# A change to a kernel

A Trainium2 kernel in raw Bass. Each change is traced through the code before it is run; then its result is given, and at the end why.

## The inputs

From the reference program:

~~~python
kernel_name = 'mk_xattn_seq_d1_seqx_r4_9a088f'
~~~

The reference program's inputs, by name, type and shape:

~~~text
x: float32 [2, 1024, 256]
ctx_768: float32 [2, 64, 192]
L0_xattn_ln1_g: float32 [256]
L0_xattn_ln1_b: float32 [256]
L0_xattn_ln2_g: float32 [256]
L0_xattn_ln2_b: float32 [256]
L0_xattn_ln3_g: float32 [256]
L0_xattn_ln3_b: float32 [256]
L0_xattn_sa_wq: float32 [256, 1024]
L0_xattn_sa_wk: float32 [256, 1024]
L0_xattn_sa_wv: float32 [256, 1024]
L0_xattn_sa_wo: float32 [1024, 256]
L0_xattn_sa_bo: float32 [256]
L0_xattn_ca_wq: float32 [256, 1024]
L0_xattn_ca_wk: float32 [192, 1024]
L0_xattn_ca_wv: float32 [192, 1024]
L0_xattn_ca_wo: float32 [1024, 256]
L0_xattn_ca_bo: float32 [256]
L0_xattn_ff_w1: float32 [256, 2048]
L0_xattn_ff_b1: float32 [2048]
L0_xattn_ff_w2: float32 [1024, 256]
L0_xattn_ff_b2: float32 [256]
~~~

## The kernel

This version passes the check below. Parts that the changes do not touch are left out, as marked.

~~~python
from contextlib import ExitStack
import concourse.bass as bass
from concourse import mybir
F32 = mybir.dt.float32
F32R = mybir.dt.float32r
ALU = mybir.AluOpType
ACT = mybir.ActivationFunctionType
AX = mybir.AxisListType.X
ds = bass.ds
P = 128
BANK = 512
EPS = 1e-5
def build_block(nc, x, cond, ln1_g, ln1_b, ln2_g, ln2_b, ln3_g, ln3_b, sa_wq, sa_wk, sa_wv, sa_wo, sa_bo,
                ca_wq, ca_wk, ca_wv, ca_wo, ca_bo, ff_w1, ff_b1, ff_w2, ff_b2, out):
    B, S, D = x.shape
# ... lines 16 to 20 left out
    NP = NH // 2
    NT = S // P
    KD = D // P
    NF = FF // P
    UP = 4
    NU = NP * UP
    UT = 4
# ... lines 28 to 30 left out
    with ExitStack() as ctx:
        def sb(name, shape, dt=F32):
            return ctx.enter_context(nc.sbuf_tensor(name, shape, dt))
        def sem(name):
            return ctx.enter_context(nc.semaphore(name))
        X = sb("X", [P, NT, D])
        hT = [sb("hT_hi", [P, KD, S], F32R), sb("hT_lo", [P, KD, S], F32R)]
        PR = sb("PR", [P, 2, UT, S])
# ... lines 39 to 51 left out
        ident = sb("ident", [P, P])
        bias_row = sb("bias_row", [P, 3, D])
        gb = sb("gb", [P, 3, 2, KD])
# ... lines 55 to 58 left out
        st = sb("st", [P, NT, 6])
        mv = sb("mv", [P, NT, 2])
        sd = sb("sd", [P, NT])
        rs = sb("rs", [P, NT])
# ... lines 63 to 69 left out
        VW_d = nc.dram_tensor("scratch_vw", [2, B, P, NP, D], F32, kind="Internal").ap()
        V_d = nc.dram_tensor("scratch_v", [NH, P, NT, P], F32, kind="Internal").ap()
        SC = [ctx.enter_context(nc.psum_tensor(f"SC{i}", [P, 2 * BANK], F32)) for i in range(2)]
        TP = [ctx.enter_context(nc.psum_tensor(f"TP{i}", [P, BANK], F32)) for i in range(2)]
        PV = ctx.enter_context(nc.psum_tensor("PV", [P, BANK], F32))
        MISC = ctx.enter_context(nc.psum_tensor("MISC", [P, BANK], F32))
        prf = PR[:, :, :, :].rearrange("p a b n -> p (a b) n")
        z = PR[:, 0, 0:2, :].rearrange("p a n -> p (a n)").rearrange("p (t d) -> p t d", d=D)
        h32 = PR[:, 0, 2:4, :]
        wk_a, wk_b, wv_a, wv_b = prf[:, 0, :], prf[0:DC - P, 1, :], prf[:, 2, :], prf[0:DC - P, 3, :]
        kblk = prf[:, 4:6, :].rearrange("p a n -> p (a n)").rearrange("p (n b c) -> p n b c", n=NP, b=B)
        vblk = prf[:, 6:8, :].rearrange("p a n -> p (a n)").rearrange("p (n b c) -> p n b c", n=NP, b=B)
# ... lines 82 to 96 stand in the diff
        m_m = sem("m_m"); m_vw = sem("m_vw")
        waited = sem("waited")
        p_id = sem("p_id"); p_blk = sem("p_blk")
        p_w = sem("p_w"); p_wo = [sem("p_wo0"), sem("p_wo1")]; p_f = sem("p_f"); p_wh = sem("p_wh")
        p_xb = sem("p_xb"); p_cn = sem("p_cn")
        s_pre = sem("s_pre"); d_pre = sem("d_pre"); a_pre = sem("a_pre")
        d_st = sem("d_st"); d_mv = sem("d_mv"); a_sd = sem("a_sd"); d_rs = sem("d_rs"); d_z = sem("d_z")
        s_tr = sem("s_tr"); d_h = sem("d_h"); a_hh = sem("a_hh"); d_hl = sem("d_hl")
        s_sc = sem("s_sc"); d_max = sem("d_max"); a_exp = sem("a_exp"); d_rd = sem("d_rd")
        s_pt = sem("s_pt"); a_ph = sem("a_ph"); d_pl = sem("d_pl"); s_pv = sem("s_pv")
        a_oh = sem("a_oh"); d_ol = sem("d_ol"); s_op = sem("s_op"); d_x = sem("d_x")
        s_qkv = sem("s_qkv"); a_qkv = sem("a_qkv"); d_qkv = sem("d_qkv")
        p_wv = sem("p_wv"); s_v = sem("s_v"); a_v = sem("a_v"); d_v = sem("d_v"); m_vst = [sem(f"m_vst{i}") for i in range(4)]
        s_cs = sem("s_cs"); d_cm = sem("d_cm"); d_cs = sem("d_cs"); a_ce = sem("a_ce")
        d_csum = sem("d_csum"); d_cr = sem("d_cr"); s_ct = sem("s_ct"); a_ch = sem("a_ch"); d_cl = sem("d_cl")
        s_co = sem("s_co"); d_cx = sem("d_cx")
        s_ff = sem("s_ff"); a_g = sem("a_g"); d_u = sem("d_u"); a_uh = sem("a_uh"); d_ul = sem("d_ul")
        s_w2 = sem("s_w2"); d_fx = sem("d_fx")
# ... lines 115 to 118 left out
        def wait_apart(eng, signal, value):
            eng.wait_ge(signal, value)
            eng.sem_inc(waited, 1)
        block = ctx.enter_context(nc.Block())
        @block.sync
        def _(sp):
            def move(to, of, signal):
                sp.dma_start(to.bitcast(F32), of.bitcast(F32)).then_inc(signal, 16)
            def load_w(p):
                for m, w in enumerate((sa_wq, sa_wk)):
                    sp.dma_start(w_raw[:, m, :, :], w.rearrange("(k p) n -> p k n", p=P)[:, :, ds(p * P, P)])\
                      .then_inc(m_w, 16)
            def load_wo(h, p):
                for half in range(2):
                    sp.dma_start(wo_raw[h][64 * half:64 * half + 64, :], sa_wo[ds(p * P + 64 * h, 64), :])\
                      .then_inc(m_wo[h], 16)
            def place_q(h, half, signal):
                r, cols = slice(64 * h, 64 * h + 64), slice(half * BANK, (half + 1) * BANK)
                move(QKS[0:64, 3 * h, cols], QKT[r, 0, cols], signal)
                move(QKS[64:128, 3 * h, cols], QKT[r, 1, cols], signal)
            def place_k(h):
                r = slice(64 * h, 64 * h + 64)
                move(QKS[0:64, 3 * h + 1:3 * h + 3, :], QKT[r, 2:4, :], m_qk[h])
                move(QKS[64:128, 3 * h + 1:3 * h + 3, :], QKT[r, 2:4, :], m_qk[h])
# ... lines 143 to 148 stand in the diff
            sp.dma_start(X[:, :, :], ca_wo.rearrange("(n p) d -> p n d", p=P)).then_inc(m_cao, 16)
            for i, v in enumerate((sa_bo, ca_bo, ff_b2)):
                sp.dma_start(bias_row[:, i, :], v.rearrange("(a n) -> a n", a=1).broadcast_to([P, D])).then_inc(m_cst, 16)
            with nc.allow_non_contiguous_dma(reason="small vectors by feature"):
                for i, (g_, b_) in enumerate(((ln1_g, ln1_b), (ln2_g, ln2_b), (ln3_g, ln3_b))):
                    sp.dma_start(gb[:, i, 0, :], g_.rearrange("(k p) -> p k", p=P)).then_inc(m_cst, 16)
                    sp.dma_start(gb[:, i, 1, :], b_.rearrange("(k p) -> p k", p=P)).then_inc(m_cst, 16)
                sp.dma_start(b1[:, :], ff_b1.rearrange("(k p) -> p k", p=P)).then_inc(m_cst, 16)
            sp.wait_ge(s_pre, 3)
            sp.dma_start(caq, ca_wq.rearrange("(k p) n -> p k n", p=P)).then_inc(m_caq, 16)
            load_w(0)
            load_wo(0, 0)
# ... lines 161 to 166 stand in the diff
                        for bb in range(B):
                            move(M_d[l, bb, :, i // 4, 256 * (i % 4):256 * (i % 4) + 256]
                                 .rearrange("p (n c) -> p n c", n=2), src[:, bb], m_scr[i % NPT])
# ... lines 170 to 178 stand in the diff
                        wait_apart(sp, p_w, g + 2)
                        load_w_next(p)
                    if not first:
                        wait_apart(sp, s_pv, NT * U0)
                        load_v(1, p)
                    wait_apart(sp, p_wo[1], g + 1)
                    load_wo_next(1, p)
                    wait_apart(sp, p_wo[0], g + 1)
# ... lines 187 to 189 left out
                    wait_apart(sp, d_qkv, NQ * (g + 1) + 3)
                    wait_apart(sp, s_sc, UT * (U0 + 2))
                    place_k(0)
                    place_q(0, 0, m_qk[0])
                    wait_apart(sp, d_qkv, NQ * (g + 1) + 4)
                    place_q(0, 1, m_q1[0])
                    wait_apart(sp, s_sc, UT * (U0 + 4))
# ... lines 197 to 199 left out
                    wait_apart(sp, s_pv, NT * (U0 + 2))
# ... lines 201 to 207 left out
                wait_apart(sp, d_qkv, NQ * (b * NP) + NQ)
# ... lines 209 to 211 left out
                for i in range(NV):
                    wait_apart(sp, d_v, b * NV + i + 1)
                    move(V_d[8 * (i % 2):8 * (i % 2) + 8, :, i // 2, :].rearrange("h p c -> p h c"), vstage[i % 4], m_vst[i % 4])
                for i in range(4):
                    wait_apart(sp, m_vst[i], 16 * (NV // 4) * (b + 1))
# ... lines 217 to 221 left out
                wait_apart(sp, p_w, b * NP + 1)
                load_w(1)
                moves(0, True, False)
                with sp.Fori(1, NP - 2) as p:
# ... lines 226 to 228 left out
                for i in range(NPT):
                    sp.wait_ge(m_scr[i], 64 * (16 // NPT))
                for h in range(2):
                    wait_apart(sp, m_qk[h], 64 * (b + 1) * NP)
                    wait_apart(sp, m_q1[h], 32 * (b + 1) * NP)
                for l in range(2):
                    move(Mx[l], M_d[l, ds(b, 1)].rearrange("a p k n -> p (a k) n"), m_m)
# ... lines 236 to 246 stand in the diff
                nc.gpsimd.tensor_copy(hi, raw).then_inc(p_wh, 1)
                pool.wait_ge(p_wh, count)
                return nc.gpsimd.tensor_tensor(lo, raw, hi.bitcast(F32), ALU.subtract)
            nc.gpsimd.memset(ident[:, :], 0.0).then_inc(p_id, 1)
            pool.wait_ge(p_id, 1)
            nc.gpsimd.affine_select(out=ident[:, :], in_=ident[:, :], compare_op=ALU.not_equal, fill=1.0,
# ... lines 253 to 257 left out
            def load_chunk(c):
                stage = f_raw[:, c % 2, :]
                if c < 4:
                    dma = pool.dma_start(stage, sa_wv[P * (c // 2):P * (c // 2 + 1), BANK * (c % 2):BANK * (c % 2 + 1)])
                elif c < 12:
                    k, n = (c - 4) // 4, (c - 4) % 4
                    dma = pool.dma_start(stage, ff_w1[P * k:P * (k + 1), BANK * n:BANK * (n + 1)])
                else:
                    dma = pool.dma_start(stage.rearrange("p (f d) -> p f d", d=D),
                                         ff_w2[2 * P * (c - 12):2 * P * (c - 11), :].rearrange("(f p) d -> p f d", p=P))
                dma.then_inc(m_f[c % 2], 16)
            def chunk(l, c):
                if c < 4:
                    return WV[l][:, c // 2, BANK * (c % 2):BANK * (c % 2 + 1)]
                if c < 12:
                    return W1[l][:, (c - 4) // 4, BANK * ((c - 4) % 4):BANK * ((c - 4) % 4 + 1)]
                return W2[l][:, 2 * (c - 12):2 * (c - 11), :].rearrange("p f d -> p (f d)")
            load_chunk(0)
            for c in range(CHUNKS):
# ... lines 277 to 280 left out
                pool.wait_ge(m_f[c % 2], 16 * (c // 2 + 1))
                done = split(f_raw[:, c % 2, :], chunk(0, c), chunk(1, c), 2 + c)
# ... lines 283 to 294 stand in the diff
                    if not (isinstance(p, int) and p == 0):
                        wait_apart(pool, s_op, 2 * UP * g - 4 * (1 - h))
                    else:
                        wait_apart(pool, d_z, NT * (3 * b + 1))
                    split(wo_raw[h][:, :], wo_s[h][0][:, :], wo_s[h][1][:, :], count).then_inc(p_wo[h], 1)
                def split_w(p, count):
                    g = b * NP + p
                    pool.wait_ge(m_w, 32 * (g + 1))
                    wait_apart(pool, s_qkv, NQ * g)
# ... lines 304 to 310 stand in the diff
                with pool.Fori(1, NP - 1) as p:
                    split_wo(0, p, base + 3 * p + 1)
                    split_w(p + 1, base + 3 * p + 2)
                    split_wo(1, p, base + 3 * p + 3)
                split_wo(0, NP - 1, base + 3 * (NP - 1) + 1)
                split_wo(1, NP - 1, base + 3 * (NP - 1) + 2)
# ... lines 317 to 330 stand in the diff
                        .then_inc(m_f[c % 2], 16)
                    wait_apart(pool, m_f[c % 2], 16 * (CHUNKS // 2 + 2 * b + c // 2 + 1))
                    split(f_raw[:, c % 2, :], chunk(0, c), chunk(1, c), base + 3 * NP + 1 + c).then_inc(p_f, 1)
        @block.tensor
        def _(pe):
            mm = nc.tensor.matmul
            pe.wait_ge(p_id, 2)
            pe.wait_ge(m_cnd, 16)
            nc.tensor.transpose(MISC[:, 0:P], cnd[:, 0:P], ident[:, :])
            nc.tensor.transpose(MISC[0:DC - P, P:2 * P], cnd[:, P:DC], ident[:, :]).then_inc(s_pre, 1)
            pe.wait_ge(d_pre, 1)
            pe.wait_ge(m_kv, 64)
            for m, (wa, wb) in enumerate(((wk_a, wk_b), (wv_a, wv_b))):
                for q in range(2):
                    for n in range(4 * q, 4 * q + 4):
                        o = SC[m][:, n * P:(n + 1) * P]
                        mm(o, wa[:, n * P:(n + 1) * P], cndT[:, 0, :], start=True, stop=False)
                        last = mm(o, wb[:, n * P:(n + 1) * P], cndT[0:DC - P, 1, :], start=False, stop=True)
                    last.then_inc(s_pre, 1)
            pe.wait_ge(m_caq, 16)
            for i in range(4):
                bank = (TP[0], TP[1], PV, MISC)[i]
                for n in (2 * i, 2 * i + 1):
                    for k in range(KD):
                        c = (n % 2) * D + k * P
                        last = nc.tensor.transpose(bank[:, c:c + P], caq[:, k, n * P:(n + 1) * P], ident[:, :])
                last.then_inc(s_pre, 1)
            pe.wait_ge(d_pre, 9)
            for i in range(16):
                bank = SC[i // 2 % 2][:, BANK * (i % 2):BANK * (i % 2 + 1)]
# ... lines 361 to 364 left out
                for a in range(2):
                    o = bank[:, 256 * a:256 * a + 256]
                    if i < 8:
                        k, n = i // 4, 2 * (i % 4) + a
                        last = mm(o, wqT[:, n, k * P:(k + 1) * P], kblk[:, n, :, :], start=True, stop=True)
# ... lines 370 to 382 stand in the diff
                    kind, half = PROJ[n]
                    m = "qk".index(kind)
                    for c, (l, r) in enumerate(TERMS):
                        for k in range(KD):
                            last = mm(bank[:, :], w_s[l][:, m, k, :], hT[r][:, k, half * BANK:(half + 1) * BANK],
                                      start=(c == 0 and k == 0), stop=(c == 2 and k == KD - 1))
                    last.then_inc(s_qkv, 1)
                def scores(tau):
                    h, qt = tau // 8 % 2, tau % 8
                    for half in range(2):
                        for l in range(2):
                            last = mm(SC[tau % 2][:, half * BANK:(half + 1) * BANK], QKS[:, 3 * h, qt * P:(qt + 1) * P],
                                      QKS[:, 3 * h + 1 + l, half * BANK:(half + 1) * BANK], start=(l == 0), stop=(l == 1))
                    last.then_inc(s_sc, 1)
                def attend(U, s, j):
                    h = s // 2
                    pe.wait_ge(d_pl, NT * U + j + 1)
                    for l in range(2):
                        last = mm(PV[:, :], VS[h][:, j, :], PT[l][:, j % NPT, :], start=(j == 0 and l == 0),
                                  stop=(j == NT - 1 and l == 1))
                    last.then_inc(s_pv, 1)
                def project_out(U, h, k):
                    for i in (2 * k, 2 * k + 1):
                        for c, (l, r) in enumerate(TERMS):
# ... lines 407 to 413 stand in the diff
                    project(n, (MISC, PV, TP[0], TP[1])[n])
                pe.wait_ge(p_f, 4 + b * CHUNKS)
                for i in range(NV):
                    bank = (SC[0][:, 0:BANK], SC[0][:, BANK:2 * BANK], SC[1][:, 0:BANK], SC[1][:, BANK:2 * BANK])[i % 4]
                    if i >= 4:
                        pe.wait_ge(d_v, b * NV + i - 3)
                    for c, (l, r) in enumerate(TERMS):
                        for k in range(KD):
                            last = mm(bank, hT[l][:, k, i // 2 * P:(i // 2 + 1) * P], WV[r][:, k, i % 2 * BANK:(i % 2 + 1) * BANK],
# ... lines 423 to 426 left out
                for tau in range(6):
                    if tau == 4:
                        pe.wait_ge(m_q1[0], 32 * (b * NP + 1))
                    if tau >= 2:
                        pe.wait_ge(a_exp, UT * NU * b + tau - 1)
                    scores(tau)
                def pair(p, first, last):
                    g, U0 = b * NP + p, b * NU + p * UP
                    for s in range(UP):
                        U = U0 + s
                        for jj in range(NT // 2):
                            if jj == 0:
                                pe.wait_ge(a_exp, UT * U + UT)
                            for j in (2 * jj, 2 * jj + 1):
                                if not (first and s == 0 and j < 2):
                                    pe.wait_ge(d_pl, NT * U + j - 1)
# ... lines 443 to 449 left out
                            if jj == 1:
                                if s % 2 == 0:
                                    pe.wait_ge(m_v[s // 2], 16 * (g + 1))
                                if not (first and s == 0):
                                    pe.wait_ge(d_ol, U)
# ... lines 455 to 465 left out
                            if jj in (0, 3) and s < 2 and not last:
# ... lines 467 to 469 left out
                                if n in (0, 1, 3) and not (first and s == 0):
                                    pe.wait_ge(d_x, 2 * U - 2 * (n == 0))
                                elif n > 0:
                                    pe.wait_ge(d_qkv, NQ * (g + 1) + n)
                                project(n, MISC)
                            if jj in (1, 2) and not (first and s == 0):
                                if jj == 1:
# ... lines 477 to 480 left out
                                    else:
                                        pe.wait_ge(d_x, 2 * U - 2)
                                else:
                                    pe.wait_ge(d_x, 2 * U - 1)
                                project_out(U - 1, (s - 1) % UP // 2, jj - 1)
                pair(0, True, False)
                with pe.Fori(1, NP - 1) as p:
                    pair(p, False, False)
                pair(NP - 1, False, True)
# ... lines 490 to 504 stand in the diff
                        for half in range(2):
                            for c, (l, r) in enumerate(TERMS):
                                for k in range(KD):
                                    last = mm(SC[t % 2][:, half * BANK:(half + 1) * BANK], hT[l][:, k, t * P:(t + 1) * P],
                                              Mx[r][:, k, half * BANK:(half + 1) * BANK],
                                              start=(c == 0 and k == 0), stop=(c == 2 and k == KD - 1))
                        last.then_inc(s_cs, 1)
                    if 2 <= t < NT + 2:
                        pe.wait_ge(p_cn, C - 1)
                        for k in range(2):
                            if t > 2:
                                pe.wait_ge(d_cl, 2 * (C - 2) + k - 1)
                            for i in range(4):
                                last = nc.tensor.transpose(TP[k][:, i * P:(i + 1) * P],
                                                           E[(t - 2) % 4][:, (4 * k + i) * P:(4 * k + i + 1) * P], ident[:, :])
                            last.then_inc(s_ct, 1)
                    if t >= 3:
                        if t == 3:
                            pe.wait_ge(m_vw, 32 * (b + 1))
                        if t >= 5:
                            pe.wait_ge(d_cx, C - 4)
                        pe.wait_ge(d_cl, 2 * (C - 3) + 2)
                        for n in range(NP):
                            for c, (l, r) in enumerate(TERMS):
                                last = mm((PV, MISC)[(t - 3) % 2][:, 0:D],
# ... lines 530 to 537 stand in the diff
                    for i in range(4):
                        bank = ((TP[0], TP[1]), (PV, MISC))[r][i // 2]
                        for c, (l, m) in enumerate(TERMS):
                            last = mm(bank[:, D * (i % 2):D * (i % 2) + D], PT[l][:, f % NPT, i * P:(i + 1) * P],
                                      W2[m][:, f, :], start=(f == 0 and c == 0 and i % 2 == 0),
# ... lines 543 to 550 stand in the diff
                            for part, col in enumerate((FF + f * P, f * P)):
                                for c, (l, m) in enumerate(TERMS):
                                    for k in range(KD):
                                        last = mm(SC[f % 2][:, part * BANK:(part + 1) * BANK], W1[l][:, k, col:col + P],
                                                  hT[m][:, k, r * BANK:(r + 1) * BANK],
# ... lines 556 to 560 left out
        def _(act):
            for i in range(16):
                bank = SC[i // 2 % 2][:, BANK * (i % 2):BANK * (i % 2 + 1)]
                act.wait_ge(s_pre, 10 + i)
                if i >= NPT:
                    act.wait_ge(m_scr[i % NPT], 64 * (i // NPT))
                nc.scalar.copy(PT[0][:, i % NPT, :], bank).then_inc(a_pre, 1)
# ... lines 568 to 579 stand in the diff
                    act.wait_ge(s_qkv, NQ * g + n + 1)
                    nc.scalar.mul(QKT[:, 2 * "qk".index(kind), half * BANK:(half + 1) * BANK], bank[:, :],
                                  SCALE if kind == "q" else 1.0).then_inc(a_qkv, 1)
                def exp(U0, tau):
                    u = tau // UT
                    act.wait_ge(d_max, UT * U0 + tau + 1)
                    nc.scalar.activation(PR[:, u % 2, tau % UT, :], SC[tau % 2][:, :], ACT.Exp,
                                         bias=nmax[:, tau % 4:tau % 4 + 1],
                                         accum_out=den[:, u % 2, tau % UT:tau % UT + 1]).then_inc(a_exp, 1)
                def split_out(U, first):
                    act.wait_ge(s_pv, NT * U + NT)
# ... lines 591 to 597 stand in the diff
                    act.wait_ge(s_v, b * NV + i + 1)
                    if i >= 4:
                        act.wait_ge(m_vst[i % 4], 16 * (b * (NV // 4) + i // 4))
# ... lines 601 to 606 stand in the diff
                    g, U0 = b * NP + p, b * NU + p * UP
                    for s in range(UP):
                        U = U0 + s
                        for jj in range(NT // 2):
                            if not last and ((s < 2 and jj == 1) or (1 <= s < 3 and jj == 0)):
                                n = 2 * s - 1 + jj
# ... lines 613 to 616 left out
                                split_qkv(g + 1, n, MISC)
                            for j in (2 * jj, 2 * jj + 1):
                                act.wait_ge(s_pt, NT * U + j + 1)
                                if not (first and s == 0 and j < NPT):
                                    act.wait_ge(s_pv, NT * U + j - NPT + 1)
                                nc.scalar.copy(PT[0][:, j % NPT, :], TP[j % 2][:, :]).then_inc(a_ph, 1)
                            if jj == 0 and not (first and s == 0):
                                split_out(U - 1, first and s == 1)
                            tau = UT * s + 5 + jj
                            if not (last and tau >= 16):
                                if jj == 3:
                                    act.wait_ge(d_rd, U + 1)
                                exp(U0, tau)
                pair(0, True, False)
# ... lines 631 to 650 stand in the diff
                        if f < NF:
                            act.wait_ge(s_ff, F + 1)
                            if r or f >= 2:
                                act.wait_ge(d_u, F - 1)
                            nc.scalar.activation(G[f % 2], SC[f % 2][:, 0:BANK], ACT.Gelu,
                                                 bias=b1[:, NF + f:NF + f + 1]).then_inc(a_g, 1)
                        if f >= 1:
                            act.wait_ge(d_u, F)
# ... lines 659 to 664 stand in the diff
            sub = ALU.subtract
            dve.wait_ge(s_pre, 1)
            V.tensor_copy(cndT[:, 0, :], MISC[:, 0:P])
            V.tensor_copy(cndT[0:DC - P, 1, :], MISC[0:DC - P, P:2 * P]).then_inc(d_pre, 1)
            dve.wait_ge(p_blk, 2)
            for m, blk in enumerate((kblk, vblk)):
                for q in range(2):
                    dve.wait_ge(s_pre, 2 + 2 * m + q)
                    for h in range(2):
                        rows = slice(64 * h, 64 * h + 64)
                        src = SC[m][rows, q * BANK:(q + 1) * BANK].rearrange("p (n b c) -> p n b c", n=4, b=B)
                        last = V.tensor_scalar(blk[rows, 4 * q:4 * q + 4, :, 64 * h:64 * h + 64], src,
                                               (SCALE, 1.0)[m], None, ALU.mult)
                    last.then_inc(d_pre, 1)
            for i in range(4):
                dve.wait_ge(s_pre, 6 + i)
                V.tensor_copy(wqT[:, 2 * i:2 * i + 2, :].rearrange("p n c -> p (n c)"),
                              (TP[0], TP[1], PV, MISC)[i][:, :]).then_inc(d_pre, 1)
            for i in range(16):
                bank = SC[i // 2 % 2][:, BANK * (i % 2):BANK * (i % 2 + 1)]
# ... lines 685 to 712 stand in the diff
                    m, cols = 2 * "qk".index(kind), slice(half * BANK, (half + 1) * BANK)
                    V.scalar_tensor_tensor(QKT[:, m + 1, cols], bank[:, :], SCALE if kind == "q" else 1.0,
                                           QKT[:, m, cols].bitcast(F32), ALU.mult, sub).then_inc(d_qkv, 1)
                def rowmax(U0, tau, fresh):
# ... lines 717 to 719 left out
                    V.tensor_reduce(nmax[:, tau % 4:tau % 4 + 1], SC[tau % 2][:, :], AX, ALU.max, negate=True).then_inc(d_max, 1)
                def split_out(U):
                    dve.wait_ge(a_oh, U + 1)
                    V.tensor_tensor(OT[1][:, :], PV[:, :], OT[0][:, :].bitcast(F32), sub).then_inc(d_ol, 1)
                def add_out(U, s, k):
                    dve.wait_ge(s_op, 2 * U + k + 1)
                    for i in (2 * k, 2 * k + 1):
                        t = UT * (s % 2) + i
                        last = V.scalar_tensor_tensor(X[:, t, :], MISC[:, D * (i % 2):D * (i % 2) + D],
                                                      rden[:, s % 2, i:i + 1], X[:, t, :], ALU.mult, ALU.add)
# ... lines 730 to 736 stand in the diff
                    dve.wait_ge(a_v, b * NV + i + 1)
                    V.tensor_tensor(vstage[i % 4][:, :, DH:P],
                                    SC[i % 4 // 2][:, BANK * (i % 2):BANK * (i % 2 + 1)].rearrange("p (h d) -> p h d", d=DH),
# ... lines 740 to 746 stand in the diff
                        U = U0 + s
                        for jj in range(NT // 2):
                            if not last and ((s < 2 and jj == 1) or (1 <= s < 3 and jj == 0)):
                                split_qkv(g + 1, 2 * s - 1 + jj, MISC)
                            if jj >= 2 and not (first and s == 0):
                                add_out(U - 1, (s - 1) % UP, jj - 2)
                            for j in (2 * jj, 2 * jj + 1):
                                dve.wait_ge(a_ph, NT * U + j + 1)
                                V.tensor_tensor(PT[1][:, j % NPT, :], TP[j % 2][:, :], PT[0][:, j % NPT, :].bitcast(F32),
                                                sub).then_inc(d_pl, 1)
                            if jj == 0:
                                if not (first and s == 0):
                                    split_out(U - 1)
                                dve.wait_ge(a_exp, UT * U + UT)
                                if not (first and s < 2):
                                    dve.wait_ge(d_x, 2 * U - 2)
                                V.reciprocal(rden[:, s % 2, :], den[:, s % 2, :]).then_inc(d_rd, 1)
# ... lines 764 to 779 stand in the diff
                        ps3 = SC[t % 2][:, :].rearrange("p (h k) -> p h k", k=T)
                        bc = lambda v: v[:, t % 2, :].rearrange("p (h a) -> p h a", a=1).to_broadcast([P, NH, T])
                        dve.wait_ge(s_cs, C + 1)
                        V.tensor_reduce(cmax[:, t % 2, :], ps3, AX, ALU.max).then_inc(d_cm, 1)
                        dve.wait_ge(d_cm, C + 1)
# ... lines 785 to 790 stand in the diff
                                        AX, ALU.add).then_inc(d_csum, 1)
                        dve.wait_ge(d_csum, C)
                        if t >= 3:
                            dve.wait_ge(p_cn, C - 2)
                        V.reciprocal(crec[:, (t - 1) % 2, :], csum[:, (t - 1) % 2, :]).then_inc(d_cr, 1)
                    if 2 <= t < NT + 2:
                        for k in range(2):
# ... lines 798 to 809 stand in the diff
                        if f < NF:
                            dve.wait_ge(a_g, F + 1)
                            if r or f >= 2:
                                dve.wait_ge(d_ul, F - 1)
                            V.scalar_tensor_tensor(U32[f % 2], SC[f % 2][:, BANK:2 * BANK], b1[:, f:f + 1], G[f % 2],
                                                   ALU.add, ALU.mult).then_inc(d_u, 1)
                        if f >= 1:
# ... lines 817 to 822 stand in the diff
                        V.tensor_tensor(xs, ((TP[0], TP[1]), (PV, MISC))[r][i][:, :], xs, ALU.add).then_inc(d_fx, 1)
_INS = ['x', 'ctx_768'] + ['L0_xattn_' + n for n in (
# ... lines 825 to 845 left out
~~~

## The check

Each version is built for the chip and then run in the instruction-level simulator with its race detector on. The run must end, and the outputs must be finite and agree with the reference within bounds. A version can fail by a data race, a semaphore race, a deadlock, NaN or inf, wrong values, a read of memory that it has not written, or a refusal by the build. The simulator fills memory that was never written with NaN and refuses most reads of bytes that still belong to an earlier tile.

## Change 1, to the kernel above

~~~diff
--- before.py
+++ after.py
@@ -82,15 +82,17 @@
         caq = prf[:, 0:2, :]
         wqT = prf[:, 2:4, :].rearrange("p a n -> p (a n)").rearrange("p (n c) -> p n c", c=D)
         E = [PR[:, 1, i, :] for i in range(4)]
-        G = [PR[:, 0, i, 0:BANK] for i in range(2)]
-        U32 = [PR[:, 0, 2 + i, 0:BANK] for i in range(2)]
+        G = [PR[:, 1, 2, i * BANK:(i + 1) * BANK] for i in range(2)]
+        U32 = [PR[:, 1, 3, i * BANK:(i + 1) * BANK] for i in range(2)]
+        XN = PR[:, 1, 0:2, :].rearrange("p a n -> p (a n)").rearrange("p (t d) -> p t d", d=D)
+        HB = [[SC[0][:, 0:BANK], SC[0][:, BANK:2 * BANK]], [PV[:, :], MISC[:, :]]]
         WV = [WV_hi, QKS[:, 4:6, :]]
         vstage = [VS[0][:, :, :], VS[1][:, :, :], VX[:, :, :], QKS[:, 3, :].rearrange("p (k c) -> p k c", c=P)]
         NV = 2 * NT
         Mx = [QKT[:, 0:2, :], QKT[:, 2:4, :]]
         vwf = QKS[:, 0:4, :].rearrange("p a n -> p (a n)").rearrange("p (l n d) -> p l n d", l=2, d=D)
         VWx = [vwf[:, 0], vwf[:, 1]]
-        m_x = sem("m_x"); m_out = sem("m_out"); m_cst = sem("m_cst"); m_cnd = sem("m_cnd")
+        m_x = sem("m_x"); x_free = sem("x_free"); m_out = sem("m_out"); m_cst = sem("m_cst"); m_cnd = sem("m_cnd")
         m_kv = sem("m_kv"); m_caq = sem("m_caq"); m_cao = sem("m_cao"); m_scr = [sem(f"m_scr{i}") for i in range(4)]
         m_w = sem("m_w"); m_wo = [sem("m_wo0"), sem("m_wo1")]; m_f = [sem("m_f0"), sem("m_f1")]
         m_qk = [sem("m_qk0"), sem("m_qk1")]; m_q1 = [sem("m_q10"), sem("m_q11")]; m_v = [sem("m_v0"), sem("m_v1")]
@@ -143,6 +145,8 @@
             def load_v(h, p):
                 move(VS[h][:, :, :], V_d[ds(2 * p + h, 1)].rearrange("a p k c -> p (a k) c"), m_v[h])
             cw = lambda w: (w[0:P, :], w[P:DC, :])
+            def load_x(b):
+                sp.dma_start(XN, x[ds(b, 1), :, :].rearrange("a (t p) d -> p (a t) d", p=P)).then_inc(m_x, 16)
             sp.dma_start(cnd[:, :], cond.rearrange("b t c -> (b t) c")).then_inc(m_cnd, 16)
             for dst, src in ((wk_a, cw(ca_wk)[0]), (wk_b, cw(ca_wk)[1]), (wv_a, cw(ca_wv)[0]), (wv_b, cw(ca_wv)[1])):
                 sp.dma_start(dst, src).then_inc(m_kv, 16)
@@ -161,6 +165,8 @@
             load_wo(1, 0)
             for i in range(16):
                 sp.wait_ge(d_pre, 10 + i)
+                if i == 7:
+                    load_x(0)
                 for l in range(2):
                     if i < 8:
                         src = PT[l][:, i % NPT, :].rearrange("p (n b c) -> p b n c", n=2, b=B)
@@ -170,9 +176,9 @@
                     else:
                         for bb in range(B):
                             move(VW_d[l, bb, :, i - 8, :], PT[l][:, i % NPT, 256 * bb:256 * bb + 256], m_scr[i % NPT])
+            sp.wait_ge(s_pre, 25)
+            sp.sem_inc(x_free, 1)
             with sp.Fori(0, B) as b:
-                sp.wait_ge(s_pre, 25)
-                sp.dma_start(X[:, :, :], x[ds(b, 1), :, :].rearrange("a (t p) d -> p (a t) d", p=P)).then_inc(m_x, 16)
                 def moves(p, first, last):
                     g, U0 = b * NP + p, b * NU + p * UP
                     if not last:
@@ -236,11 +242,15 @@
                 wait_apart(sp, s_sc, UT * NU * (b + 1))
                 for l in range(2):
                     move(VWx[l], VW_d[l, ds(b, 1)].rearrange("a p n d -> p (a n) d"), m_vw)
+                wait_apart(sp, s_ct, 2 * NT * (b + 1))
+                load_x(1 - b)
                 for r in range(2):
                     wait_apart(sp, d_fx, 2 * (2 * b + r + 1))
                     sp.dma_start(out[ds(b, 1), 512 * r:512 * r + 512, :].rearrange("a (t p) d -> p (a t) d", p=P),
                                  X[:, 4 * r:4 * r + 4, :]).then_inc(m_out, 16)
                 wait_apart(sp, m_out, 32 * (b + 1))
+                sp.sem_inc(x_free, 1)
+                wait_apart(sp, m_x, 16 * (b + 2))
         @block.gpsimd
         def _(pool):
             def split(raw, hi, lo, count):
@@ -283,12 +293,14 @@
                 done.then_inc(p_f, 1)
             NW0 = 1 + CHUNKS
             with pool.Fori(0, B) as b:
-                def add_bias(i):
-                    pool.wait_ge(d_z, NT * (3 * b + i + 1))
+                def add_bias(i, r):
+                    pool.wait_ge(d_z, NT * (3 * b + i) + 4 * r + 4)
                     if i == 0:
                         pool.wait_ge(m_cst, 16 * 10)
-                    nc.gpsimd.tensor_tensor(X[:, :, :], X[:, :, :],
-                                            bias_row[:, i:i + 1, :].to_broadcast([P, NT, D]), ALU.add).then_inc(p_xb, 1)
+                        pool.wait_ge(x_free, b + 1)
+                    rows = slice(4 * r, 4 * r + 4)
+                    nc.gpsimd.tensor_tensor(X[:, rows, :], (XN if i == 0 else X)[:, rows, :],
+                                            bias_row[:, i:i + 1, :].to_broadcast([P, 4, D]), ALU.add).then_inc(p_xb, 1)
                 def split_wo(h, p, count):
                     g = b * NP + p
                     pool.wait_ge(m_wo[h], 32 * (g + 1))
@@ -304,7 +316,8 @@
                     split(w_raw[:, :, :, :], w_s[0][:, :, :, :], w_s[1][:, :, :, :], count).then_inc(p_w, 1)
                 per_b = 3 * NP + 4
                 base = NW0 + b * per_b
-                add_bias(0)
+                add_bias(0, 0)
+                add_bias(0, 1)
                 split_wo(0, 0, base + 1)
                 split_w(1, base + 2)
                 split_wo(1, 0, base + 3)
@@ -317,14 +330,17 @@
                 pool.wait_ge(m_w, 32 * ((b + 1) * NP + 1))
                 wait_apart(pool, s_qkv, NQ * (b + 1) * NP)
                 split(w_raw[:, :, :, :], w_s[0][:, :, :, :], w_s[1][:, :, :, :], base + 3 * NP).then_inc(p_w, 1)
-                add_bias(1)
+                add_bias(1, 0)
                 for t in range(NT):
                     C = b * NT + t
                     pool.wait_ge(d_cr, C + 1)
                     e3 = E[t % 4].rearrange("p (h k) -> p h k", k=T)
                     nc.gpsimd.tensor_tensor(e3, e3, crec[:, t % 2, :].rearrange("p (h a) -> p h a", a=1)
                                             .to_broadcast([P, NH, T]), ALU.mult).then_inc(p_cn, 1)
-                add_bias(2)
+                    if t == 2:
+                        add_bias(1, 1)
+                add_bias(2, 0)
+                add_bias(2, 1)
                 wait_apart(pool, s_co, NT * (b + 1))
                 for c in range(4):
                     pool.dma_start(f_raw[:, c % 2, :], sa_wv[P * (c // 2):P * (c // 2 + 1), BANK * (c % 2):BANK * (c % 2 + 1)])\
@@ -370,13 +386,12 @@
                     else:
                         last = mm(o, vblk[:, i - 8, a, :], X[:, i - 8, :], start=True, stop=True)
                 last.then_inc(s_pre, 1)
-            def transpose_h(L):
-                for n in range(4):
-                    r, k = n // 2, n % 2
-                    pe.wait_ge(d_z, NT * L + 4 * r + 4)
+            def transpose_h(L, r):
+                pe.wait_ge(d_z, NT * L + 4 * r + 4)
+                for k in range(2):
                     for i in range(4):
-                        last = nc.tensor.transpose(SC[r][:, k * BANK + i * P:k * BANK + (i + 1) * P],
-                                                   z[:, 4 * r + i, k * P:(k + 1) * P], ident[:, :])
+                        last = nc.tensor.transpose(HB[r][k][:, i * P:(i + 1) * P], z[:, 4 * r + i, k * P:(k + 1) * P],
+                                                   ident[:, :])
                     last.then_inc(s_tr, 1)
             with pe.Fori(0, B) as b:
                 def project(n, bank):
@@ -407,7 +422,8 @@
                             last = mm(MISC[:, D * (i % 2):D * (i % 2) + D], OT[l][:, i * P:(i + 1) * P],
                                       wo_s[h][r][:, :], start=(c == 0), stop=(c == 2))
                     last.then_inc(s_op, 1)
-                transpose_h(3 * b)
+                for r in range(2):
+                    transpose_h(3 * b, r)
                 pe.wait_ge(d_hl, 4 * (3 * b) + 4)
                 pe.wait_ge(p_w, b * NP + 1)
                 for n in range(NQ):
@@ -490,15 +506,23 @@
                 UE = (b + 1) * NU
                 for j in (NT - 2, NT - 1):
                     attend(UE - 1, 3, j)
+                transpose_h(3 * b + 1, 0)
                 pe.wait_ge(d_ol, UE)
                 for k in range(2):
                     pe.wait_ge(d_x, 2 * UE - 2 + k)
                     project_out(UE - 1, 1, k)
-                transpose_h(3 * b + 1)
-                pe.wait_ge(d_hl, 4 * (3 * b + 1) + 4)
+                L2, L3 = 3 * b + 1, 3 * b + 2
                 pe.wait_ge(m_m, 32 * (b + 1))
                 for t in range(NT + 3):
                     C = b * NT + t
+                    if t == 2:
+                        transpose_h(L2, 1)
+                    if t == 3:
+                        pe.wait_ge(d_h, 4 * L2 + 4)
+                    if t in (0, NT // 2):
+                        pe.wait_ge(d_hl, 4 * L2 + (2 if t == 0 else 4))
+                    if t == NT + 2:
+                        transpose_h(L3, 0)
                     if t < NT:
                         if t >= 2:
                             pe.wait_ge(d_cs, C - 1)
@@ -530,8 +554,6 @@
                                           PT[l][:, (2 * (t - 3) + n // 4) % NPT, (n % 4) * P:(n % 4 + 1) * P], VWx[r][:, n, :],
                                           start=(n == 0 and c == 0), stop=(n == NP - 1 and c == 2))
                         last.then_inc(s_co, 1)
-                transpose_h(3 * b + 2)
-                pe.wait_ge(d_hl, 4 * (3 * b + 2) + 4)
                 pe.wait_ge(p_f, CHUNKS)
                 def ff_down(F, r, f):
                     pe.wait_ge(d_ul, F + 1)
@@ -543,8 +565,11 @@
                                       stop=(f == NF - 1 and c == 2), skip_group_check=True)
                     last.then_inc(s_w2, 1)
                 for r in range(2):
+                    pe.wait_ge(d_hl, 4 * L3 + 2 * r + 2)
                     for f in range(NF + 2):
                         F = b * 2 * NF + r * NF + f
+                        if r == 0 and f == 2:
+                            transpose_h(L3, 1)
                         if f < NF:
                             if r or f >= 2:
                                 pe.wait_ge(d_u, F - 1)
@@ -568,12 +593,13 @@
             for i in range(NPT):
                 act.wait_ge(m_scr[i], 64 * (16 // NPT))
             with act.Fori(0, B) as b:
-                def norm(L):
-                    act.wait_ge(d_mv, NT * (L + 1))
-                    nc.scalar.activation(sd[:, :], mv[:, :, 1], ACT.Sqrt, bias=EPS).then_inc(a_sd, 1)
-                    for n in range(4):
-                        r, k = n // 2, n % 2
-                        act.wait_ge(d_h, 4 * L + n + 1)
+                def root(L, r):
+                    act.wait_ge(d_mv, NT * L + 4 * r + 4)
+                    nc.scalar.activation(sd[:, 4 * r:4 * r + 4], mv[:, 4 * r:4 * r + 4, 1], ACT.Sqrt, bias=EPS)\
+                        .then_inc(a_sd, 1)
+                def split_h(L, r):
+                    for k in range(2):
+                        act.wait_ge(d_h, 4 * L + 2 * r + k + 1)
                         nc.scalar.copy(hT[0][:, k, r * BANK:(r + 1) * BANK], h32[:, k, r * BANK:(r + 1) * BANK]).then_inc(a_hh, 1)
                 def split_qkv(g, n, bank):
                     kind, half = PROJ[n]
@@ -591,7 +617,9 @@
                     if not first:
                         act.wait_ge(s_op, 2 * U)
                     nc.scalar.copy(OT[0][:, :], PV[:, :]).then_inc(a_oh, 1)
-                norm(3 * b)
+                for step in (root, split_h):
+                    for r in range(2):
+                        step(3 * b, r)
                 for n in range(NQ):
                     split_qkv(b * NP, n, (MISC, PV, TP[0], TP[1])[n])
                 for i in range(NV):
@@ -601,6 +629,7 @@
                     nc.scalar.copy(vstage[i % 4][:, :, 0:DH],
                                    SC[i % 4 // 2][:, BANK * (i % 2):BANK * (i % 2 + 1)].rearrange("p (h d) -> p h d", d=DH))\
                         .then_inc(a_v, 1)
+                act.wait_ge(p_xb, 6 * b + 2)
                 for tau in range(5):
                     exp(b * NU, tau)
                 def pair(p, first, last):
@@ -631,20 +660,29 @@
                 with act.Fori(1, NP - 1) as p:
                     pair(p, False, False)
                 pair(NP - 1, False, True)
+                L2, L3 = 3 * b + 1, 3 * b + 2
+                root(L2, 0)
                 split_out((b + 1) * NU - 1, False)
-                norm(3 * b + 1)
-                for t in range(NT + 2):
+                split_h(L2, 0)
+                root(L2, 1)
+                for t in range(NT + 3):
                     C = b * NT + t
                     if t < NT:
                         act.wait_ge(d_cs, C + 1)
                         nc.scalar.activation(E[t % 4], E[t % 4], ACT.Exp).then_inc(a_ce, 1)
-                    if t >= 2:
+                    if t == 1:
+                        split_h(L2, 1)
+                    if t == NT + 1:
+                        root(L3, 0)
+                    if t == NT + 2:
+                        split_h(L3, 0)
+                    if 2 <= t < NT + 2:
                         for k in range(2):
                             act.wait_ge(s_ct, 2 * (C - 2) + k + 1)
                             if t >= 4:
                                 act.wait_ge(s_co, C - 3)
                             nc.scalar.copy(PT[0][:, (2 * (t - 2) + k) % NPT, :], TP[k][:, :]).then_inc(a_ch, 1)
-                norm(3 * b + 2)
+                root(L3, 1)
                 for r in range(2):
                     for f in range(NF + 1):
                         F = b * 2 * NF + r * NF + f
@@ -659,6 +697,8 @@
                             if r or f - 1 >= NPT:
                                 act.wait_ge(s_w2, F - NPT)
                             nc.scalar.copy(PT[0][:, (f - 1) % NPT, :], U32[(f - 1) % 2]).then_inc(a_uh, 1)
+                        if r == 0 and f == 1:
+                            split_h(L3, 1)
         @block.vector
         def _(dve):
             V = nc.vector
@@ -685,28 +725,29 @@
                 dve.wait_ge(a_pre, i + 1)
                 V.tensor_tensor(PT[1][:, i % NPT, :], bank, PT[0][:, i % NPT, :].bitcast(F32), sub).then_inc(d_pre, 1)
             with dve.Fori(0, B) as b:
-                def norm(L, i):
-                    for t in range(NT):
-                        V.bn_stats(st[:, t, :], X[:, t, :]).then_inc(d_st, 1)
-                    wait_apart(dve, d_st, NT * (L + 1))
-                    for t in range(NT):
+                def stats(L, tiles, src):
+                    for t in tiles:
+                        V.bn_stats(st[:, t, :], src[:, t, :]).then_inc(d_st, 1)
+                    wait_apart(dve, d_st, NT * L + tiles[-1] + 1)
+                    for t in tiles:
                         V.bn_aggr(mv[:, t, :], st[:, t, :]).then_inc(d_mv, 1)
-                    dve.wait_ge(a_sd, L + 1)
-                    V.reciprocal(rs[:, :], sd[:, :]).then_inc(d_rs, 1)
-                    dve.wait_ge(d_rs, L + 1)
-                    for t in range(NT):
-                        V.tensor_scalar(z[:, t, :], X[:, t, :], mv[:, t, 0:1], rs[:, t:t + 1], sub, ALU.mult).then_inc(d_z, 1)
-                    for n in range(5):
-                        r, k = n // 2, n % 2
-                        if n < 4:
-                            dve.wait_ge(s_tr, 4 * L + n + 1)
-                            V.tensor_scalar(h32[:, k, r * BANK:(r + 1) * BANK], SC[r][:, k * BANK:(k + 1) * BANK],
-                                            gb[:, i, 0, k:k + 1], gb[:, i, 1, k:k + 1], ALU.mult, ALU.add).then_inc(d_h, 1)
-                        if n >= 1:
-                            r, k = (n - 1) // 2, (n - 1) % 2
-                            dve.wait_ge(a_hh, 4 * L + n)
-                            V.tensor_tensor(hT[1][:, k, r * BANK:(r + 1) * BANK], h32[:, k, r * BANK:(r + 1) * BANK],
-                                            hT[0][:, k, r * BANK:(r + 1) * BANK].bitcast(F32), sub).then_inc(d_hl, 1)
+                def scale(L, r, src):
+                    rows = slice(4 * r, 4 * r + 4)
+                    dve.wait_ge(a_sd, 2 * L + r + 1)
+                    V.reciprocal(rs[:, rows], sd[:, rows]).then_inc(d_rs, 1)
+                    dve.wait_ge(d_rs, 2 * L + r + 1)
+                    for t in range(4 * r, 4 * r + 4):
+                        V.tensor_scalar(z[:, t, :], src[:, t, :], mv[:, t, 0:1], rs[:, t:t + 1], sub, ALU.mult).then_inc(d_z, 1)
+                def gain(L, r, i):
+                    for k in range(2):
+                        dve.wait_ge(s_tr, 4 * L + 2 * r + k + 1)
+                        V.tensor_scalar(h32[:, k, r * BANK:(r + 1) * BANK], HB[r][k], gb[:, i, 0, k:k + 1],
+                                        gb[:, i, 1, k:k + 1], ALU.mult, ALU.add).then_inc(d_h, 1)
+                def split_h(L, r):
+                    for k in range(2):
+                        dve.wait_ge(a_hh, 4 * L + 2 * r + k + 1)
+                        V.tensor_tensor(hT[1][:, k, r * BANK:(r + 1) * BANK], h32[:, k, r * BANK:(r + 1) * BANK],
+                                        hT[0][:, k, r * BANK:(r + 1) * BANK].bitcast(F32), sub).then_inc(d_hl, 1)
                 def split_qkv(g, n, bank):
                     kind, half = PROJ[n]
                     dve.wait_ge(a_qkv, NQ * g + n + 1)
@@ -730,7 +771,13 @@
                     last.then_inc(d_x, 1)
                 dve.wait_ge(m_x, 16 * (b + 1))
                 dve.wait_ge(m_cst, 160)
-                norm(3 * b, 0)
+                stats(3 * b, range(NT), XN)
+                for r in range(2):
+                    scale(3 * b, r, XN)
+                for r in range(2):
+                    gain(3 * b, r, 0)
+                for r in range(2):
+                    split_h(3 * b, r)
                 for n in range(NQ):
                     split_qkv(b * NP, n, (MISC, PV, TP[0], TP[1])[n])
                 for i in range(NV):
@@ -740,7 +787,7 @@
                                     vstage[i % 4][:, :, 0:DH].bitcast(F32), sub).then_inc(d_v, 1)
                 for tau in range(6):
                     rowmax(b * NU, tau, tau < 4)
-                dve.wait_ge(p_xb, 3 * b + 1)
+                dve.wait_ge(p_xb, 6 * b + 2)
                 def pair(p, first, last):
                     g, U0 = b * NP + p, b * NU + p * UP
                     for s in range(UP):
@@ -764,16 +811,22 @@
                             tau = UT * s + 6 + jj
                             if not (last and tau >= 16):
                                 rowmax(U0, tau, False)
+                            if last and s == 3 and jj == 3:
+                                dve.wait_ge(d_x, 2 * U)
+                                stats(3 * b + 1, range(NT // 2), X)
                 pair(0, True, False)
                 with dve.Fori(1, NP - 1) as p:
                     pair(p, False, False)
                 pair(NP - 1, False, True)
+                L2, L3 = 3 * b + 1, 3 * b + 2
+                scale(L2, 0, X)
                 split_out((b + 1) * NU - 1)
-                for k in range(2):
-                    add_out((b + 1) * NU - 1, 3, k)
+                gain(L2, 0, 1)
+                add_out((b + 1) * NU - 1, 3, 0)
+                split_h(L2, 0)
+                add_out((b + 1) * NU - 1, 3, 1)
                 dve.wait_ge(d_x, 2 * NU * (b + 1))
-                norm(3 * b + 1, 1)
-                dve.wait_ge(p_xb, 3 * b + 2)
+                stats(L2, range(NT // 2, NT), X)
                 for t in range(NT + 3):
                     C = b * NT + t
                     if t < NT:
@@ -785,6 +838,8 @@
                         if t >= 4:
                             dve.wait_ge(s_ct, 2 * (C - 3))
                         V.tensor_tensor(E[t % 4].rearrange("p (h k) -> p h k", k=T), ps3, bc(cmax), sub).then_inc(d_cs, 1)
+                    if t == 0:
+                        scale(L2, 1, X)
                     if 1 <= t < NT + 1:
                         dve.wait_ge(a_ce, C)
                         V.tensor_reduce(csum[:, (t - 1) % 2, :], E[(t - 1) % 4].rearrange("p (h k) -> p h k", k=T),
@@ -798,12 +853,25 @@
                             dve.wait_ge(a_ch, 2 * (C - 2) + k + 1)
                             slot = (2 * (t - 2) + k) % NPT
                             V.tensor_tensor(PT[1][:, slot, :], TP[k][:, :], PT[0][:, slot, :].bitcast(F32), sub).then_inc(d_cl, 1)
+                    if t == 1:
+                        gain(L2, 1, 1)
+                        split_h(L2, 1)
+                    if t == NT:
+                        dve.wait_ge(d_cx, b * NT + NT // 2)
+                        stats(L3, range(NT // 2), X)
+                    if t == NT + 1:
+                        scale(L3, 0, X)
+                    if t == NT + 2:
+                        gain(L3, 0, 2)
+                        split_h(L3, 0)
                     if t >= 3:
+                        if t in (3, 3 + NT // 2):
+                            dve.wait_ge(p_xb, 6 * b + 3 + t // 5)
                         dve.wait_ge(s_co, C - 2)
                         V.tensor_tensor(X[:, t - 3, :], (PV, MISC)[(t - 3) % 2][:, 0:D], X[:, t - 3, :], ALU.add).then_inc(d_cx, 1)
                 dve.wait_ge(d_cx, NT * (b + 1))
-                norm(3 * b + 2, 2)
-                dve.wait_ge(p_xb, 3 * b + 3)
+                stats(L3, range(NT // 2, NT), X)
+                scale(L3, 1, X)
                 for r in range(2):
                     for f in range(NF + 1):
                         F = b * 2 * NF + r * NF + f
@@ -817,6 +885,10 @@
                             dve.wait_ge(a_uh, F)
                             V.tensor_tensor(PT[1][:, (f - 1) % NPT, :], U32[(f - 1) % 2],
                                             PT[0][:, (f - 1) % NPT, :].bitcast(F32), sub).then_inc(d_ul, 1)
+                        if r == 0 and f == 1:
+                            gain(L3, 1, 2)
+                            split_h(L3, 1)
+                    dve.wait_ge(p_xb, 6 * b + 5 + r)
                     dve.wait_ge(s_w2, NF * (2 * b + r + 1))
                     for i in range(2):
                         xs = X[:, 4 * r + 2 * i:4 * r + 2 * i + 2, :].rearrange("p t d -> p (t d)")
~~~

### Trace

1. Hunks in order. (a) G and U32 move to PR[:,1,2] and PR[:,1,3]; XN is PR[:,1,0:2]; HB names SC[0]'s two banks, PV and MISC; x_free is added. (b) load_x fills XN and increments m_x. (c) load_x(0) at i == 7; x_free incremented after s_pre 25; the load into X goes. (d) At the end of a batch, load_x(1 - b) after s_ct, then x_free and a wait on m_x. (e) Pool: add_bias in halves, six p_xb per batch. (f) PE: transpose_h by half into HB, moved into the attention tail, cross loop and FF loop. (g) ACT: root and split_h by half, a wait on p_xb before exp. (h) DVE: stats, scale, gain and split_h by half, with new p_xb waits.

2. Is kblk still read when load_x(0) overwrites prf[:,4:6]? kblk is used by PE for i < 8. s_pre counts 1 + 4 + 4 = 9 before that loop, and ACT waits `s_pre, 10 + i`. d_pre stands at 1 + 4 + 4 = 9 before the splits, so sp's wait `d_pre, 10 + i` at i = 7 is 17, after a_pre 8, after s_pre 17. Every kblk matmul is complete by then. vblk is prf[:,6:8], apart from XN.

3. The removed load into X carried the wait on s_pre 25, since X holds ca_wo until i = 15. The first write of X is now Pool's `tensor_tensor(X[:, rows, :], XN...)`, behind `x_free, b + 1`; sp increments x_free after s_pre 25. At b = 1 it needs 2, which follows m_out 32, so the output DMA has read X. DVE reads XN and not X before that.

4. m_x: 16 from load_x(0), 32 from the load in b = 0, 48 in b = 1. DVE waits 16 and 32; sp waits 32 and 48 at the batch ends, so no two loads are in flight on one semaphore. The b = 1 load fetches x[0], in bounds, unused. `1 - b` on a loop value is an expression form not otherwise printed; no printed line shows it refused.

5. Does load_x(1 - b) overwrite a live E[0] or E[1]? It waits s_ct 2·NT·(b+1), so the transposes of all 8 tiles are done; Pool's normalisation, DVE's csum and ACT's exp come before those through p_cn. G and U32 use E[2] and E[3]: ACT has waited s_ct for tile 7 before its first Gelu, and U32 waits a_g. XN and G/U32 do not overlap, and neither touches z or h32 in PR[:,0].

6. Does attention overwrite XN early? exp with tau = 4 writes PR[:,1,0]. ACT waits `p_xb, 6 * b + 2`, both halves of add_bias(0). Those wait d_z +4 and +8, after DVE's scale; the stats reads precede it. Pool needs only DVE, m_cst and sp there, so ACT's wait closes no cycle.

7. Counts for p_xb: (0,0), (0,1), (1,0), (1,1), (2,0), (2,1) are 6b+1 to 6b+6. DVE at t = 3 waits 6b+3 (3 // 5 = 0) for rows 0-3; at t = 7 it waits 6b+4 for rows 4-7; the FF end waits 6b+5+r. All match the rows written.

8. Early stats of L2: at s = 3, jj = 3, U = UE - 1, and d_x 2U means units through UE-2 are added. The last unit adds t = 4·1 + i, rows 4-7 only. Rows 0-3 are therefore final. Rows 4-7 wait d_x 2·NU·(b+1). For L3, `d_cx, b*NT + 4` at t = 8 covers rows 0-3, since tile 4 was added at t = 7. The DVE page warns that program order alone does not protect a same-engine read-after-write; these waits supply the order. mv reaches scale through a_sd, rs through d_rs.

9. a_sd: root runs r = 0 then 1 for each L, so 2L + r + 1 is right; d_h, a_hh and d_hl are 4L + 2r + k + 1 in the same order on both engines.

10. Does transpose_h(L2, 0) strike a live SC[0]? PE passed a_exp UT·UE at jj = 0 of the last unit, so no score is left unread. DVE's gain reads SC[0] before split_h; cross scores at t = 0 wait d_hl 4·L2 + 2. That also covers hT columns 0:512 for t = 0..3; t = 4 waits for the other half.

11. HB[1] at t = 2 is PV and MISC. d_z 8·L2 + 8 follows d_x 2·UE, and PE had waited d_ol UE, so both are read out. The cross output first writes PV at t = 3, after d_h 4·L2 + 4. The PSUM page describes error on any two engines in one bank and quadrant; here each handover has a semaphore.

12. A cycle in the tail? DVE runs scale(L2,0), split_out, gain, add_out 0, split_h, add_out 1. PE puts transpose_h before project_out; ACT runs root, split_out, split_h. gain needs only PE's transpose, add_out 0 needs d_ol already given, and split_h needs ACT's copy. The second project_out needs add_out 0. It proceeds.

13. A cycle in the cross loop? DVE t = 0 gives d_z +8 after ACT's root(L2,1), issued before its loop. DVE t = 1 gives d_cr, then waits s_tr; PE reaches t = 2 and transposes before waiting on p_cn. ACT t = 1 copies. Pool's add_bias(1,1) after tile 2 needs that d_z only. At t = 9 ACT's root(L3,0) needs DVE's t = 8 stats, then copies tile 7; DVE t = 9 takes those, then scales; PE t = 10 transposes into SC[0], whose last tile (6) was read. Its output of tile 7 needs d_cx 6, given at DVE t = 8.

14. FF: PE r = 0 needs d_hl 4·L3 + 2. At f = 2 it transposes into PV and MISC, after d_z +8, hence after all d_cx. DVE at the end of f = 1 waits that; ACT's split_h follows its U32[0] copy, which DVE needed first. The r = 1 accumulators in PV and MISC wait d_hl 4·L3 + 4. PT reuse by ACT is covered: root(L3,1) waits d_mv after d_cx, hence s_co 8(b+1).

15. Next batch: DVE's program order puts scale after its last d_fx read of PV and MISC, so transpose_h's d_z waits cover the banks. hT is free, as ACT has waited every s_ff. Operands are legal: Pool touches SBUF only, HB slices are one bank of 512 columns.

16. Weighing: no fault is found. The riskiest access is load_x(1 - b) into E's bytes during the FF, closed by `wait_apart(sp, s_ct, 2 * NT * (b + 1))`; next is Pool's write of X, closed by `x_free, b + 1`. A pass is expected; the remainder is left-out lines and the `1 - b` index.

Verdict before the run: it passes the check (chance of passing: 86 in 100).

### Result

The version passed the check.

## Why change 1 passed

A near version failed with a data race:

~~~text
RaceCondition: Single-core race (core 0)
READ(X) without proper synchronization with prior op WRITE(X) which is DVE instruction #680, but this READ is only synchronized with DVE instructions through #679.
Prior Instruction I-6746 : DVE TensorScalarPtr wait:S[s_op]>=R[DVE_tmp_6743] out=[dt.float32@X_set+512:[[2048, 128], [1, 256]]] in=[dt.float32@MISC_set:[[512, 128], [1, 256]], dt.float32@rden_set+2:[[8, 128], [1, 1]], dt.float32@X_set+512:[[2048, 128], [1, 256]]] op0=AluOpType.mult reverse0=False op1=AluOpType.add reverse1=False apply_transpose=False is_tensor_scalar_addr=False is_scalar_tensor_tensor=True is_tensor_tensor_scan=False negate_second_output=False 
[cut]
~~~

From that version to this one:

~~~diff
--- before.py
+++ after.py
@@ -813,4 +813,5 @@
                                 rowmax(U0, tau, False)
                             if last and s == 3 and jj == 3:
+                                dve.wait_ge(d_x, 2 * U)
                                 stats(3 * b + 1, range(NT // 2), X)
                 pair(0, True, False)
~~~

The weakest place is the early `stats(3 * b + 1, range(NT // 2), X)` at `last and s == 3 and jj == 3`. In that same jj, `add_out(U - 1, (s - 1) % UP, jj - 2)` writes X rows 2 and 3, and `bn_stats` reads rows 0 to 3 soon after on the same engine. The added `dve.wait_ge(d_x, 2 * U)` orders the read.

The near version lacks only that line. Its message names the DVE write at `X_set+512`, which is row 2 at 256 elements a row. `rden_set+2` means slot 0, i = 2, so it is the k = 1 call of an even s, here s = 2, whose call stands just ahead of the read; the reader is likely `bn_stats` of row 2, as the message prints only the writer. Rows 0 and 1 were already ordered: PE waits `d_x, 2*U - 1` before the projection whose `s_op` the k = 1 call awaits. No other wait covered k = 1.

The rule, that DVE queue order does not order a read after a write, is what the message and the one-line repair show together, and it agrees with the Trainium skill's VectorE page, which says DRAIN does not make such a read safe. Before the change, `dve.wait_ge(d_x, 2 * NU * (b + 1))` stood ahead of all the statistics of this second norm. Rows 4 to 7 still wait on it. The near version on a chip: not run.

The trace in hindsight. The forecast was right. Step 8 decided it: with U = UE - 1 it read d_x at 2U as all units through UE - 2, found that the last unit adds only rows 4 to 7, and cited the VectorE warning for why the wait is needed. Step 16 ranked `load_x(1 - b)` as riskiest, while the near version broke at step 8's read.



Step 4 left `1 - b` on a loop value open as a form not otherwise printed; the pass settles that the build takes it. Step 16 also left the omitted lines as doubt, which the pass settles for the simulator only.

To carry over. When a read is moved earlier on the same VectorE queue, into the iteration that issues the last writes of those rows, look for a wait on the writer's own semaphore at the count of the last write, and count which calls earlier cross-engine waits already cover.
